# A change to a kernel

A Trainium2 kernel in raw Bass for eight cores. Each change is traced through the code before it is run; then its result is given, and at the end why.

## The inputs

The reference program's inputs, by name, type and shape, before any split over the cores:

~~~text
L0_attn_a_x: float32 [8, 2048, 1024]
L0_attn_a_Wq: float32 [1024, 1024]
L0_attn_a_Wk: float32 [1024, 1024]
L0_attn_a_Wv: float32 [1024, 1024]
L0_attn_b_norm1_w: float32 [1024]
L0_attn_b_Wq: float32 [1024, 1024]
L0_attn_b_Wk: float32 [1024, 1024]
L0_attn_b_Wv: float32 [1024, 1024]
L0_attn_b_beta_w: float32 [1024, 1]
L0_attn_b_beta_b: float32 [1]
L0_attn_b_Wo: float32 [1024, 1024]
L0_attn_b_alpha_logit: float32 [1024]
L0_attn_b_norm2_w: float32 [1024]
L0_attn_b_w_gate: float32 [1024, 2048]
L0_attn_b_w_up: float32 [1024, 2048]
L0_attn_b_w_down: float32 [2048, 1024]
L0_ffn_w_router: float32 [1024]
L0_ffn_W1: float32 [1024, 4096]
L0_ffn_b1: float32 [4096]
L0_ffn_W2: float32 [4096, 1024]
L0_ffn_b2: float32 [1024]
~~~

## The kernel

This version passes the check below. Parts that the changes do not touch are left out, as marked.

~~~python
import numpy as np
import ml_dtypes
from contextlib import ExitStack
import concourse.bass as bass
import concourse.mybir as mybir
from concourse.bass_utils import run_bass_kernel_spmd
F32 = mybir.dt.float32
BF16 = mybir.dt.bfloat16
I32 = mybir.dt.int32
AF = mybir.ActivationFunctionType
ALU = mybir.AluOpType
AX = mybir.AxisListType.X
BF = ml_dtypes.bfloat16
P = 128
B = 8
T = 2048
D = 1024
HID = 2048
FF = 4096
GAMMA = 0.96875
C2 = 256
NT = T // P
ND = D // P
# ... lines 24 to 34 stand in the diff
    c['ident32'] = np.eye(P, dtype=np.float32)
    c['ones32'] = np.ones((P, P), dtype=np.float32)
    jj = np.arange(P)[:, None]
    ii = np.arange(P)[None, :]
    c['mask_jle'] = (jj <= ii).astype(np.float32).astype(BF)
    c['mask_jlt'] = (jj < ii).astype(np.float32).astype(BF)
    c['eps_ln'] = np.full((P, 1), 1e-05, dtype=np.float32)
    c['eps_rms'] = np.full((P, 1), 1e-06, dtype=np.float32)
    mean_scale = [-1.0 if bi in DVE_STATS else -32.0 for bi in range(B)]
    c['mean_scale'] = np.tile(np.array(mean_scale, dtype=np.float32), (P, 1))
    return c
SIGNALS = [
    [('a_wv0', 16), ('ab_qmm', 8)],
    [('a_wv1', 16), ('ab_qev', 8)],
    [('a_wq', 16), ('ab_vecs', 80)],
    [('a_wk', 16), ('ab_wq_ld', 16)],
    [('a_wvsum_v', 1), ('ab_kev', 16)],
# ... lines 52 to 77 stand in the diff
    [('a_mmm', 8), ('ab_dldq', 128)],
    [('a_scan', 8), ('ab_dldv', 128)],
    [('a_prod', 16), ('ab_dGmm', 16)],
    [('a_xadd', 256), ('ab_wk_ld', 16)],
    [('ab_wv_ld', 16)],
    [('ab_wo_ld', 16)],
    [('ab_dVtr', 16)],
# ... lines 85 to 169 left out
    [('ld_c', 128)],
# ... lines 171 to 186 left out
class Mem:
    def __init__(self, nc, es):
        self.nc = nc
        self.es = es
    def sb(self, name, shape, dtype):
        return self.es.enter_context(self.nc.sbuf_tensor(name, list(shape), dtype))
    def ps(self, name, shape, dtype=F32):
        return self.es.enter_context(self.nc.psum_tensor(name, list(shape), dtype))
# ... lines 195 to 201 stand in the diff
        wD[nm] = nc.dram_tensor(nm, shape, F32, kind='ExternalInput').ap()
    cD = {}
    for nm, arr in consts.items():
        dt = BF16 if arr.dtype == BF else F32
        cD[nm] = nc.dram_tensor('c_' + nm, list(arr.shape), dt, kind='ExternalInput').ap()
    out = nc.dram_tensor('out', [T, D], F32, kind='ExternalOutput').ap()
    sel_dram = nc.dram_tensor('sel_dram', [T // 2, D], BF16)
    upd_dram = nc.dram_tensor('upd_dram', [T // 2, D], F32)
    y_dram = nc.dram_tensor('y_dram', [T, D], F32)
    q_dram = nc.dram_tensor('q_dram', [D, T], BF16)
    k_dram = nc.dram_tensor('k_dram', [T, D], BF16)
    vema_dram = nc.dram_tensor('vema_dram', [D, T], BF16)
    kv_scr = nc.dram_tensor('kv_scr', [2 * T, 2 * D], BF16)
# ... lines 215 to 223 stand in the diff
    for line in SIGNALS:
        h = b.es.enter_context(nc.semaphore(line[0][0]))
        base = 0
        for name, count in line:
            handles[name], bases[name], totals[name] = (h, base, count)
            base += count
    def sem(name):
        return handles[name]
    def at(name, count):
        return bases[name] + count
    def total(name):
        return totals[name]
    bc_reg = nc.gpsimd.alloc_register('bc_reg')
    x_tok = b.sb('x_tok', (P, NT * D), F32)
    cS = {}
    for nm, arr in consts.items():
        dt = BF16 if arr.dtype == BF else F32
        cS[nm] = b.sb('cs_' + nm, arr.shape, dt)
    st = {nm: b.sb('st_' + nm, (P, NT), F32) for nm in ['rstd', 'nmr']}
    bn12 = b.sb('st_bn12', (P, 12 * NT), F32)
    ag2 = b.sb('st_ag2', (P, 2 * NT), F32)
    yst = {nm: b.sb('yst_' + nm, (P, 129), F32) for nm in ['vsum']}
    yag = b.sb('yst_ag', (P, 256), F32)
    swv_tmp = b.sb('swv_tmp', (1, 1), F32)
    idx_tok = b.sb('idx_tok', (P, NT), I32)
    fb1_s = b.sb('fb1_s', (P, FF // P), F32)
# ... lines 250 to 262 stand in the diff
        return nc.alloc_sbuf_tensor_at(name, list(shape), dtype, offset=arena + int(kib * 1024))
    m_tok = at_kib('m_tok', (P, NT * D), BF16, 0)
    xln_fm = at_kib('xln_fm', (P, ND * T), BF16, 32)
    wbufA = at_kib('wbufA', (P, ND * D), BF16, 64)
    xb_buf_ = at_kib('xb_buf', (P, 2 * 2 * D), F32, 80)
    q_scr = xb_buf_[:, 0:T]
    prod_scr = xb_buf_[:, T:2 * T]
    tmp_buf_ = at_kib('tmp_buf', (P, 2 * 2 * D), F32, 96)
    rot_ = at_kib('rot', (P, 2 * D), BF16, 112)
    xln_rot = [rot_[:, 0:D], rot_[:, D:2 * D]]
    b2_bc = at_kib('b2_bc', (P, D), F32, 116)
    wvs_row = at_kib('wvs_row', (1, D), F32, 120)
# ... lines 275 to 297 left out
    fb2row = prod_scr[0:1, 0:D]
    rrow = wvs_row
    srow = q_scr[0:1, 0:T]
    def emit_attn_a():
        wv32 = at_kib('wv32', (P, ND * D), F32, 0)
        y_fm = at_kib('y_fm', (P, ND * T), BF16, 0)
# ... lines 304 to 320 stand in the diff
        yps = [es_ps.enter_context(nc.psum_tensor(f'yps{i}', [P, D], F32)) for i in range(2)]
        qps = es_ps.enter_context(nc.psum_tensor('qps', [P, D], F32))
        trq = es_ps.enter_context(nc.psum_tensor('trq', [P, D], BF16))
        try_ = es_ps.enter_context(nc.psum_tensor('try', [P, D], BF16))
        es_ps.close()
        es_ps = ExitStack()
# ... lines 327 to 343 stand in the diff
                s.dma_start(out=wv32[:, 4 * h * D:4 * (h + 1) * D].rearrange('p (k n) -> p k n', k=4),
                            in_=wD['aWv'].rearrange('(k p) n -> p k n', p=P)[:, 4 * h:4 * h + 4, :]).then_inc(sem(f'a_wv{h}'), 16)
# ... lines 346 to 355 stand in the diff
                            in_=x_all[bi:bi + 2, tt * P:(tt + 1) * P, :].rearrange('b p d -> p b d')).then_inc(sem(f'a_ld{k}'), 16)
        @blk.gpsimd
        def attn_a_gpsimd(g):
# ... lines 359 to 390 stand in the diff
            def stats(gi):
                js = [j for j in range(4) if 4 * (gi % 2) + j not in DVE_STATS]
                s.drain()
                for q, j in enumerate(js):
                    n = 4 * gi + j
                    u = unit_of(n)
                    s.wait_ge(sem(f'a_ld{u % NSLOT}'), at(f'a_ld{u % NSLOT}', 16 * (u // NSLOT + 1)))
                    s.activation(out=scr_s[:, q * D:(q + 1) * D], in_=x_tile(n), func=AF.Identity, scale=1.0 / (32.0 * D),
                                 accum_out=mv[:, 2 * n:2 * n + 1])
                s.drain()
                for q, j in enumerate(js):
                    n = 4 * gi + j
# ... lines 403 to 408 stand in the diff
                    s.drain()
                ii = s.activation(out=scr_s[:, dt % 3 * D:(dt % 3 + 1) * D], in_=wv32[:, dt * D:(dt + 1) * D], func=AF.Identity,
                                  accum_out=wvs_col[:, dt:dt + 1])
# ... lines 412 to 455 stand in the diff
                    t.wait_ge(sem('a_yev'), at('a_yev', tt))
                for dt in range(ND):
# ... lines 458 to 492 stand in the diff
                    t.wait_ge(sem('a_scan'), at('a_scan', c - 1))
                for nq in range(4):
                    for dt in range(ND):
                        ii = t.matmul(mps[c % 2][:, nq * 512:(nq + 1) * 512], lhsT=wk16[:, dt * D + c * P:dt * D + (c + 1) * P],
                                      rhs=y_fm[:, dt * T + nq * 512:dt * T + (nq + 1) * 512],
                                      start=(dt == 0), stop=(dt == ND - 1))
                ii.then_inc(sem('a_mmm'), 1)
        @blk.vector
        def attn_a_vector(v):
            v.wait_ge(sem('a_wv0'), at('a_wv0', 16))
# ... lines 503 to 562 stand in the diff
            v.tensor_reduce(out=wvs_mean, in_=qps[:, :], axis=AX, op=ALU.add)
            v.drain()
            v.tensor_scalar(out=wvs_mean, in0=wvs_mean, scalar1=-1.0 / D, scalar2=None, op0=ALU.mult)
            v.drain()
# ... lines 567 to 607 stand in the diff
                v.tensor_tensor_scan(out=sc[:, 1:T], data0=decay[:, 1:T], data1=mps[c % 2][:, 1:T], initial=0.0,
                                     op0=ALU.mult, op1=ALU.add).then_inc(sem('a_scan'), 1)
                v.drain()
                v.tensor_copy(sc[:, 0:1], sc[:, 1:2])
                v.drain()
                for side in range(2):
                    tt = c + side * (NT // 2)
                    v.tensor_tensor(out=x_tok[:, tt * D:(tt + 1) * D], in0=x_tok[:, tt * D:(tt + 1) * D],
                                    in1=sc[:, side::2], op=ALU.mult).then_inc(sem('a_prod'), 1)
    def bn_tile_hook(v, tt):
        v.drain()
        v.bn_stats(bn12[:, 12 * tt:12 * tt + 6], x_tok[:, tt * D:tt * D + 512])
        v.bn_stats(bn12[:, 12 * tt + 6:12 * tt + 12], x_tok[:, tt * D + 512:(tt + 1) * D])
    def emit_mod(inv, post_tile=None):
        V = f'v{inv}_'
        selv = sel_dram.ap()
        updv = upd_dram.ap()
        NQ4 = FF // D
        @blk.gpsimd
        def mod_gpsimd(g):
            g.wait_ge(sem('a_xadd'), at('a_xadd', total('a_xadd'))) if inv == 0 else (g.wait_ge(sem('ab_m_xadd'), at('ab_m_xadd', total('ab_m_xadd'))), g.wait_ge(sem('ab_pkadd'), at('ab_pkadd', total('ab_pkadd'))))
            g.dma_start(out=rrow[0:1, 0:D], in_=wD['f_router']).then_inc(sem(V + 'md_ldr'), 16)
            g.dma_start(out=w1buf[:, :].rearrange('p (k n) -> p k n', k=ND), in_=wD['fW1'].rearrange('(k p) n -> p k n', p=P)[:, :, 0:D]).then_inc(sem(V + 'md_ldw1'), 16)
            g.dma_start(out=w2buf[:, :].rearrange('p (k n) -> p k n', k=ND), in_=wD['fW2'].rearrange('(k p) n -> p k n', p=P)[:, 0:ND, :]).then_inc(sem(V + 'md_ldw2'), 16)
            if inv == 0:
                g.dma_start(out=fb1_s[:, :], in_=wD['fb1']).then_inc(sem('ld_fb1'), 16)
            g.dma_start(out=fb2row, in_=wD['fb2']).then_inc(sem(V + 'md_ldfb2'), 16)
# ... lines 635 to 638 left out
            for q in range(NQ4):
                if q + 1 < NQ4:
                    g.wait_ge(sem(V + 'h1_mm'), at(V + 'h1_mm', 8 * (q + 1)))
                    g.dma_start(out=w1buf[:, :].rearrange('p (k n) -> p k n', k=ND), in_=wD['fW1'].rearrange('(k p) n -> p k n', p=P)[:, :, (q + 1) * D:(q + 2) * D]).then_inc(sem(V + 'md_ldw1'), 16)
                for rt in range(8):
# ... lines 644 to 649 left out
                    if q > 0:
                        ii = g.dma_start(out=updv[rt * P:(rt + 1) * P, :], in_=stage_scr[par], accum_op=ALU.add)
# ... lines 652 to 654 left out
                if q + 1 < NQ4:
                    g.wait_ge(sem(V + 'h2_mm'), at(V + 'h2_mm', 8 * (q + 1)))
                    g.dma_start(out=w2buf[:, :].rearrange('p (k n) -> p k n', k=ND), in_=wD['fW2'].rearrange('(k p) n -> p k n', p=P)[:, (q + 1) * ND:(q + 2) * ND, :]).then_inc(sem(V + 'md_ldw2'), 16)
# ... lines 658 to 665 left out
        def mod_vector(v):
# ... lines 667 to 681 left out
            v.tensor_reduce(out=swv_tmp[0:1, 0:1], in_=rrow[0:1, :], axis=AX, op=ALU.add).then_inc(sem(V + 'sumr0'), 1)
# ... lines 683 to 712 left out
            v.tensor_scalar(out=msc_mw[:, :], in0=msc_rank[:, :], scalar1=float(T // 2), scalar2=None, op0=ALU.is_lt).then_inc(sem(V + 'rank'), 1)
# ... lines 714 to 767 left out
        def mod_scalar(s):
# ... lines 769 to 771 left out
            s.activation(out=st['rstd'][:, :], in_=st['rstd'][:, :], func=AF.Exp, scale=-0.5).then_inc(sem(V + 'rstd'), 1)
# ... lines 773 to 775 left out
            for tt in range(NT):
                if tt >= 2:
                    s.wait_ge(sem(f'{V}md_scat{(tt - 2) % 2}'), at(f'{V}md_scat{(tt - 2) % 2}', 16 * ((tt - 2) // 2 + 1)))
                s.activation(out=augb[tt % 2], in_=x_tok[:, tt * D:(tt + 1) * D], func=AF.Identity, scale=st['rstd'][:, tt:tt + 1], bias=st['nmr'][:, tt:tt + 1]).then_inc(sem(V + 'aug'), 1)
# ... lines 780 to 850 left out
        def mod_sync(s):
            s.wait_ge(sem(V + 'md_scat0'), at(V + 'md_scat0', total(V + 'md_scat0')))
            s.wait_ge(sem(V + 'md_scat1'), at(V + 'md_scat1', total(V + 'md_scat1')))
            s.dma_start(out=sel_tok[:, :].rearrange('p (c f) -> p c f', c=8), in_=sel_dram.ap().rearrange('(c p) f -> p c f', p=P)).then_inc(sem(V + 'md_selld'), 16)
# ... lines 855 to 897 left out
    ab_s1 = yag[:, 48:64]
# ... lines 899 to 908 left out
    def emit_attnb():
# ... lines 910 to 917 left out
        def attn_b_gpsimd(g):
            g.wait_ge(sem('v0_xadd'), at('v0_xadd', total('v0_xadd')))
            g.dma_start(out=n1w, in_=wD['b_n1']).then_inc(sem(V + 'vecs'), 16)
            g.dma_start(out=n2w, in_=wD['b_n2']).then_inc(sem(V + 'vecs'), 16)
            g.dma_start(out=alph, in_=wD['b_alpha']).then_inc(sem(V + 'vecs'), 16)
            g.dma_start(out=btw, in_=wD['b_betaw']).then_inc(sem(V + 'vecs'), 16)
            g.dma_start(out=swv_tmp[0:1, 0:1], in_=wD['b_betab']).then_inc(sem(V + 'vecs'), 16)
            g.dma_start(out=wbufA[:, :].rearrange('p (k n) -> p k n', k=ND), in_=wD['bWq'].rearrange('(k p) n -> p k n', p=P)).then_inc(sem(V + 'wq_ld'), 16)
# ... lines 926 to 933 left out
            g.dma_start(out=wbufA[:, :].rearrange('p (k n) -> p k n', k=ND), in_=wD['bWk'].rearrange('(k p) n -> p k n', p=P)).then_inc(sem(V + 'wk_ld'), 16)
            g.wait_ge(sem(V + 'kmm'), at(V + 'kmm', NT))
            g.dma_start(out=wbufA[:, :].rearrange('p (k n) -> p k n', k=ND), in_=wD['bWv'].rearrange('(k p) n -> p k n', p=P)).then_inc(sem(V + 'wv_ld'), 16)
            g.wait_ge(sem(V + 'vmm'), at(V + 'vmm', ND))
            g.dma_start(out=wbufA[:, :].rearrange('p (k n) -> p k n', k=ND), in_=wD['bWo'].rearrange('(k p) n -> p k n', p=P)).then_inc(sem(V + 'wo_ld'), 16)
            for k in range(NCK):
# ... lines 940 to 946 left out
                g.dma_start(out=kvscr[T + k * P:T + (k + 1) * P, :], in_=vtok_c[:, :]).then_inc(sem('ab_ovt'), 16)
# ... lines 948 to 958 left out
        def attn_b_vector(v):
# ... lines 960 to 978 left out
            v.tensor_scalar(out=ab_eb[:, :], in0=ab_asig[:, :], scalar1=-1.0, scalar2=1.0, op0=ALU.mult, op1=ALU.add).then_inc(sem(V + 'eb'), 1)
            hfm = xfm16[:, :].rearrange('p (dt t) -> p dt t', dt=ND)
            for tt in range(NT):
# ... lines 982 to 987 left out
                v.tensor_scalar(out=x_tok[:, tt * D:(tt + 1) * D], in0=x_tok[:, tt * D:(tt + 1) * D], scalar1=ab_s1[:, tt:tt + 1], scalar2=ab_nb[:, tt:tt + 1], op0=ALU.mult, op1=ALU.add).then_inc(sem(V + 'xl'), 1)
# ... lines 989 to 1096 left out
                        v.tensor_tensor(out=Mst[kp][:, 0:P], in0=cS['ident16'][:, :], in1=A2c[:, 0:P], op=ALU.subtract)
                        v.tensor_scalar(out=Mst[kp][:, P:C2], in0=A2c[:, P:C2], scalar1=-1.0, scalar2=None, op0=ALU.mult)
                        v.memset(Mst[kp][:, C2:C2 + P], 0.0)
                        v.tensor_tensor(out=Mst[kp][:, C2 + P:2 * C2], in0=cS['ident16'][:, :], in1=A2c[:, C2 + P:2 * C2], op=ALU.subtract)
# ... lines 1101 to 1110 left out
            for k in range(NCK):
# ... lines 1112 to 1149 left out
                for tm in range(2):
                    tt = 2 * k + tm
                    for nh in range(2):
                        src = psR[:, nh * 512:(nh + 1) * 512] if tm == 0 else psA[nh][:, 0:512]
                        v.tensor_tensor(out=x_tok[:, tt * D + nh * 512:tt * D + (nh + 1) * 512], in0=src, in1=x_tok[:, tt * D + nh * 512:tt * D + (nh + 1) * 512], op=ALU.add).then_inc(sem(V + 'dWo_ev'), 1)
        @blk.scalar
        def attn_b_scalar(s):
# ... lines 1157 to 1166 left out
            s.activation(out=ab_rstd[:, :], in_=ab_q2[:, :], func=AF.Exp, scale=-0.5).then_inc(sem(V + 'rstd'), 1)
# ... lines 1168 to 1178 left out
            for tt in range(NT):
# ... lines 1180 to 1182 left out
                s.activation(out=xln_rot[tt % 2], in_=x_tok[:, tt * D:(tt + 1) * D], func=AF.Identity, scale=asc[:, tt:tt + 1], bias=bsc[:, tt:tt + 1]).then_inc(sem(V + 'hem'), 1)
# ... lines 1184 to 1411 left out
        def attn_b_sync(s):
            for k in range(ND):
                s.wait_ge(sem(V + 'qev'), at(V + 'qev', k + 1))
                s.dma_start(out=q_dram[k * P:(k + 1) * P, :], in_=qkst[k % 2]).then_inc(sem(V + f'qst{k % 2}'), 16)
            for tt in range(NT):
                s.wait_ge(sem(V + 'kev'), at(V + 'kev', tt + 1))
                s.dma_start(out=k_dram[tt * P:(tt + 1) * P, :], in_=qkst[tt % 2][:, 0:1024]).then_inc(sem(V + f'kst{tt % 2}'), 16)
            for k in range(ND):
                s.wait_ge(sem(V + 'vscan'), at(V + 'vscan', k + 1))
                s.dma_start(out=vema_dram[k * P:(k + 1) * P, :], in_=qkst[k % 2]).then_inc(sem(V + f'vst{k % 2}'), 16)
# ... lines 1422 to 1427 left out
            for k in range(NCK):
# ... lines 1429 to 1436 left out
                s.dma_start(out=ktokP[k % 2].rearrange('p (tm d) -> p tm d', tm=2), in_=k_dram[k * C2:(k + 1) * C2, :].rearrange('(tm p) d -> p tm d', p=P)).then_inc(sem(V + 'dldk'), 16)
                s.dma_start(out=qP[k % 2].rearrange('p (dt t) -> p dt t', dt=ND), in_=q_dram[:, k * C2:(k + 1) * C2].rearrange('(dt p) t -> p dt t', p=P)).then_inc(sem(V + 'dldq'), 16)
                s.dma_start(out=vfmP[k % 2].rearrange('p (dt t) -> p dt t', dt=ND), in_=vema_dram[:, k * C2:(k + 1) * C2].rearrange('(dt p) t -> p dt t', p=P)).then_inc(sem(V + 'dldv'), 16)
# ... lines 1440 to 1447 left out
            for k in range(NCK):
# ... lines 1449 to 1462 left out
                s.dma_start(out=ktokS.rearrange('p (tm d) -> p tm d', tm=2), in_=k_dram[k * C2:(k + 1) * C2, :].rearrange('(tm p) d -> p tm d', p=P)).then_inc(sem('ab_ikt'), 16)
                s.dma_start(out=qS.rearrange('p (dt t) -> p dt t', dt=ND), in_=q_dram[:, k * C2:(k + 1) * C2].rearrange('(dt p) t -> p dt t', p=P)).then_inc(sem('ab_iq'), 16)
                s.dma_start(out=vtokS, in_=kvscr[T + k * P:T + (k + 1) * P, :]).then_inc(sem('ab_ivt'), 16)
# ... lines 1466 to 1470 left out
    def emit_mlp():
# ... lines 1472 to 1475 left out
        def mlp_vector(v):
# ... lines 1477 to 1487 left out
            v.tensor_tensor(out=ab_ms[:, :], in0=ab_ms[:, :], in1=ag2[:, 1::2], op=ALU.add).then_inc(sem(V + 'm_ms'), 1)
# ... lines 1489 to 1493 left out
            for fh in range(2):
# ... lines 1495 to 1501 left out
                for tb in range(NTB):
# ... lines 1503 to 1510 left out
                    for ttl in range(4):
# ... lines 1512 to 1514 left out
                        for nh in range(2):
                            src = psA[4 + ttl % 2][:, 0:512] if nh == 0 else psR[:, ttl % 2 * 512:ttl % 2 * 512 + 512]
                            v.tensor_tensor(out=x_tok[:, tt * D + nh * 512:tt * D + (nh + 1) * 512], in0=src, in1=x_tok[:, tt * D + nh * 512:tt * D + (nh + 1) * 512], op=ALU.add).then_inc(sem(V + 'm_xadd'), 1)
            v.drain()
            for tt in range(NT):
                v.wait_ge(sem(V + f'pk{tt % 2}'), at(V + f'pk{tt % 2}', 16 * (tt // 2 + 1)))
                v.drain()
                v.tensor_tensor(out=x_tok[:, tt * D:(tt + 1) * D], in0=pk_st[tt % 2], in1=x_tok[:, tt * D:(tt + 1) * D], op=ALU.add).then_inc(sem(V + 'pkadd'), 1)
                bn_tile_hook(v, tt)
        @blk.scalar
        def mlp_scalar(s):
# ... lines 1526 to 1528 left out
            s.activation(out=ab_rstd[:, :], in_=ab_rstd[:, :], func=AF.Exp, scale=-0.5).then_inc(sem(V + 'm_rstd'), 1)
            s.drain()
            for tt in range(NT):
                if tt >= 2:
                    s.wait_ge(sem(V + 'm_hev'), at(V + 'm_hev', 2 * (tt - 1)))
                s.activation(out=xln_rot[tt % 2], in_=x_tok[:, tt * D:(tt + 1) * D], func=AF.Identity, scale=ab_rstd[:, tt:tt + 1]).then_inc(sem(V + 'm_hem'), 1)
# ... lines 1535 to 1584 left out
        def mlp_gpsimd(g):
            for fh in range(2):
# ... lines 1587 to 1590 left out
                g.dma_start(out=wg_buf[:, :].rearrange('p (k n) -> p k n', k=ND), in_=wD['b_gate'].rearrange('(k p) n -> p k n', p=P)[:, :, fh * D:(fh + 1) * D]).then_inc(sem(V + f'wg{fh}'), 16)
# ... lines 1592 to 1596 left out
                g.dma_start(out=wu_buf[:, :].rearrange('p (k n) -> p k n', k=ND), in_=wD['b_up'].rearrange('(k p) n -> p k n', p=P)[:, :, fh * D:(fh + 1) * D]).then_inc(sem(V + f'wu{fh}'), 16)
# ... lines 1598 to 1602 left out
                g.dma_start(out=wd_buf[:, :].rearrange('p (k n) -> p k n', k=ND), in_=wD['b_down'].rearrange('(k p) n -> p k n', p=P)[:, fh * ND:(fh + 1) * ND, :]).then_inc(sem(V + f'wd{fh}'), 16)
        @blk.sync
        def mlp_sync(s):
            s.wait_ge(sem(V + 'm_xadd'), at(V + 'm_xadd', total(V + 'm_xadd')))
            s.wait_ge(sem(V + 'm_dmm'), at(V + 'm_dmm', total(V + 'm_dmm')))
            for tt in range(NT):
                if tt >= 2:
                    s.wait_ge(sem(V + 'pkadd'), at(V + 'pkadd', tt - 1))
                s.dma_start(out=pk_st[tt % 2], in_=y_dram[tt * P:(tt + 1) * P, :]).then_inc(sem(V + f'pk{tt % 2}'), 16)
# ... lines 1612 to 1617 left out
    def final_store(g):
        ov_ = out.rearrange('(tt p) d -> p tt d', p=P)
        xv_ = x_tok[:, :].rearrange('p (tt d) -> p tt d', tt=NT)
        for j in range(4):
            g.wait_ge(sem('v1_xadd'), at('v1_xadd', 4 * (j + 1)))
            g.dma_start(out=ov_[:, 4 * j:4 * j + 4, :], in_=xv_[:, 4 * j:4 * j + 4, :]).then_inc(sem('st_out'), 16)
        g.wait_ge(sem('st_out'), at('st_out', total('st_out')))
_CACHE = {}
def kernel(L0_attn_a_x, L0_attn_a_Wq, L0_attn_a_Wk, L0_attn_a_Wv, L0_attn_b_norm1_w, L0_attn_b_Wq, L0_attn_b_Wk, L0_attn_b_Wv, L0_attn_b_beta_w, L0_attn_b_beta_b, L0_attn_b_Wo, L0_attn_b_alpha_logit, L0_attn_b_norm2_w, L0_attn_b_w_gate, L0_attn_b_w_up, L0_attn_b_w_down, L0_ffn_w_router, L0_ffn_W1, L0_ffn_b1, L0_ffn_W2, L0_ffn_b2):
    x = np.ascontiguousarray(np.asarray(L0_attn_a_x, dtype=np.float32))
    consts = build_consts()
# ... lines 1629 to 1641 stand in the diff
~~~

## The check

Each version is built for the chip and then run in the instruction-level simulator with its race detector on. The run must end, and the outputs must be finite and agree with the reference within bounds. A version can fail by a data race, a semaphore race, a deadlock, NaN or inf, wrong values, a read of memory that it has not written, or a refusal by the build. The simulator fills memory that was never written with NaN and refuses most reads of bytes that still belong to an earlier tile. The race detector takes semaphore waits and drains, with what follows from them, as order. Queue order serves between TensorE's matmuls and transposes, except in the row-tile case below; on another engine it does not order a compute instruction's write after an earlier compute instruction's read, whatever the distance. It also counts as data races, when nothing orders them, two engines on one PSUM bank and 32-partition quadrant, reads included; two matmuls from different row tiles of one tiling mode into one bank and quadrant; and two Pool instructions in which different Q7 cores both read or both write the same 16 partitions, the cores being counted from each operand's start partition. A wait on an engine's compute instruction covers its earlier compute instructions. Most reads of SBUF or PSUM bytes last written under another tensor's name are refused, padding included.

## Change 1, to the kernel above

~~~diff
--- before.py
+++ after.py
@@ -24,11 +24,10 @@
 NDC = T // C2
 GELU_A = float(2.0 * np.sqrt(2.0 / np.pi))
 GELU_C = 0.044715
-DVE_STATS = (3, 7)
-DVE_ROWS = (6, 7)
+DVE_STATS = (0, 4)
 NGRP = 2 * NT
 NUNIT = 4 * NT
-NSLOT = 6
+NSLOT = 8
 def build_consts():
     c = {}
     c['ident16'] = np.eye(P, dtype=np.float32).astype(BF)
@@ -52,26 +51,26 @@
     [('a_wvsum_s', 1), ('ab_m_dmm', 32)],
     [('a_wvdiag', 1), ('ab_pkadd', 16)],
     [('a_wvmm', 1), ('ab_m_xadd', 64)],
-    [('a_ld0', 176), ('ab_dWo_mm', 8)],
-    [('a_ld1', 176), ('ab_dKtr', 16)],
-    [('a_ld2', 176), ('ab_dKtr_ev', 16)],
-    [('a_ld3', 176), ('ab_bev', 1)],
-    [('a_ld4', 160), ('ab_kss', 16)],
-    [('a_ld5', 160), ('ab_krec', 16)],
-    [('a_ownld', 128), ('ab_park', 64)],
-    [('a_ownvar', 8), ('ab_kssm', 16)],
-    [('a_ownrstd', 8), ('ab_s1', 1)],
-    [('a_ownnmr', 8), ('ab_q2v', 1)],
+    [('a_ld0', 128), ('ab_dWo_mm', 8)],
+    [('a_ld1', 128), ('ab_dKtr', 16)],
+    [('a_ld2', 128), ('ab_dKtr_ev', 16)],
+    [('a_ld3', 128), ('ab_bev', 1)],
+    [('a_ld4', 128), ('ab_kss', 16)],
+    [('a_ld5', 128), ('ab_krec', 16)],
+    [('ab_park', 64)],
+    [('a_ld6', 128), ('ab_kssm', 16)],
+    [('a_ld7', 128), ('ab_s1', 1)],
+    [('ab_q2v', 1)],
     [('a_ownln', 16), ('ab_asig', 1)],
     [('a_owntr', 16), ('ab_eb', 1)],
     [('a_ownev', 16), ('ab_xl', 16)],
-    [('a_qmm', 32), ('ab_qst0', 64)],
-    [('a_qev', 32), ('ab_qst1', 64)],
+    [('a_qmm', 16), ('ab_qst0', 64)],
+    [('a_qev', 16), ('ab_qst1', 64)],
     [('a_stat', 32), ('ab_kst0', 128)],
     [('a_coef', 32), ('ab_kst1', 128)],
-    [('a_diag', 32), ('ab_btwn', 1)],
-    [('a_ymm', 32), ('ab_bbmm', 1)],
-    [('a_rows', 16), ('ab_bsig', 1)],
+    [('a_diag', 128), ('ab_btwn', 1)],
+    [('a_ymm', 64), ('ab_bbmm', 1)],
+    [('ab_bsig', 1)],
     [('a_ysum', 16), ('ab_vst0', 64)],
     [('a_ytr', 16), ('ab_vst1', 64)],
     [('a_yev', 16), ('ab_dldk', 128)],
@@ -195,7 +194,6 @@
 def build_nc():
     consts = build_consts()
     nc = bass.Bass('TRN2', target_bir_lowering=False)
-    x_own = nc.dram_tensor('x_own', [T, D], F32, kind='ExternalInput').ap()
     x_all = nc.dram_tensor('x_all', [B, T, D], F32, kind='ExternalInput').ap()
     wD = {}
     for nm, shape in [('aWq', [D, D]), ('aWk', [D, D]), ('aWv', [D, D]), ('f_router', [1, D]), ('fW1', [D, FF]), ('fb1', [P, FF // P]), ('fW2', [FF, D]), ('fb2', [1, D]), ('b_n1', [P, D // P]), ('bWq', [D, D]), ('bWk', [D, D]), ('bWv', [D, D]), ('b_betaw', [P, D // P]), ('b_betab', [1, 1]), ('bWo', [D, D]), ('b_alpha', [P, D // P]), ('b_n2', [P, D // P]), ('b_gate', [D, HID]), ('b_up', [D, HID]), ('b_down', [HID, D])]:
@@ -215,9 +213,9 @@
     es = ExitStack()
     with es:
         b = Mem(nc, es)
-        emit(b, consts, cD, wD, x_own, x_all, out, sel_dram, upd_dram, y_dram, q_dram, k_dram, vema_dram, kv_scr)
+        emit(b, consts, cD, wD, x_all, out, sel_dram, upd_dram, y_dram, q_dram, k_dram, vema_dram, kv_scr)
     return nc
-def emit(b, consts, cD, wD, x_own, x_all, out, sel_dram, upd_dram, y_dram, q_dram, k_dram, vema_dram, kv_scr):
+def emit(b, consts, cD, wD, x_all, out, sel_dram, upd_dram, y_dram, q_dram, k_dram, vema_dram, kv_scr):
     nc = b.nc
     blk = b.es.enter_context(nc.Block())
     handles, bases, totals = ({}, {}, {})
@@ -250,13 +248,13 @@
     mv = b.sb('a_mv', (P, 2 * B * NT), F32)
     dotw = b.sb('a_dotw', (P, B * NT), F32)
     coef = b.sb('a_coef', (P, B * NT), F32)
-    inv4 = b.sb('a_inv4', (P, 8), F32)
+    inv4 = b.sb('a_inv4', (P, 4), F32)
     aw8 = b.sb('a_aw8', (P, 2 * B), F32)
     nbias = b.sb('a_nbias', (P, NT), F32)
-    obn = b.sb('a_obn', (P, 24), F32)
-    oag = b.sb('a_oag', (P, 4), F32)
-    orst = b.sb('a_orst', (P, 2), F32)
-    onmr = b.sb('a_onmr', (P, 2), F32)
+    orst = b.sb('a_orst', (P, NT), F32)
+    onmr = b.sb('a_onmr', (P, NT), F32)
+    nmean = b.sb('a_nmean', (P, NT), F32)
+    inv8 = b.sb('a_inv8', (P, B * NT), F32)
     sbn = b.sb('a_sbn', (P, 12), F32)
     arena = (nc.sbuf_base + 31) // 32 * 32
     def at_kib(name, shape, dtype, kib):
@@ -304,17 +302,16 @@
         wq16 = at_kib('wq16', (P, ND * D), BF16, 32)
         wk16 = at_kib('wk16', (P, ND * D), BF16, 32)
         ring = at_kib('ring', (P, 2 * NSLOT * D), F32, 48)
+        wvd = at_kib('wvd', (P, D), F32, 32)
         s_fm = at_kib('s_fm', (P, 2 * T), F32, 64)
         decay = at_kib('decay', (P, T), F32, 80)
-        wvs_bc = at_kib('wvs_bc', (P, D), F32, 96)
-        own = at_kib('own', (P, 2 * D), F32, 100)
-        ownln = at_kib('ownln', (P, 2 * D), BF16, 108)
-        ownfm = at_kib('ownfm', (P, D), BF16, 112)
-        ysum = at_kib('ysum', (P, D), F32, 114)
-        y16 = at_kib('y16', (P, D), BF16, 118)
-        scr_s = at_kib('scr_s', (P, 3 * D), BF16, 118 + 10)
-        scr_v = at_kib('scr_v', (P, 2 * D), BF16, 120)
-        diag = at_kib('diag', (P, 2 * 4 * P), F32, 124)
+        wvs_bc = at_kib('wvs_bc', (P, D), F32, 112)
+        ownln = at_kib('ownln', (P, D), BF16, 116)
+        ownfm = at_kib('ownfm', (P, D), BF16, 118)
+        y16 = at_kib('y16', (P, D), BF16, 120)
+        scr_v = at_kib('scr_v', (P, 2 * D), BF16, 122)
+        diag = at_kib('diag', (P, B * P), F32, 126)
+        scr_s = at_kib('scr_s', (P, 3 * D), BF16, 130)
         wvs_col = yag[:, 0:ND]
         wvs_mean = yag[:, ND:ND + 1]
         es_ps = ExitStack()
@@ -327,17 +324,13 @@
         mps = [es_ps.enter_context(nc.psum_tensor(f'mps{i}', [P, T], F32)) for i in range(2)]
         es_ps.close()
         y_fm3 = y_fm[:, :].rearrange('p (dt t) -> p dt t', dt=ND)
-        own_v = x_own.rearrange('(tt p) d -> p tt d', p=P)
         def x_tile(n):
             slot = n % (2 * NSLOT)
             return ring[:, slot * D:(slot + 1) * D]
         def unit_of(n):
             return n // 2
-        def diag_of(g, j):
-            at_ = (g % 2) * 4 + j
-            return diag[:, at_ * P:(at_ + 1) * P]
-        def rows_on_pe(g):
-            return 4 if g % 2 == 0 else 2
+        def diag_of(n):
+            return diag[:, n % B * P:(n % B + 1) * P]
         @blk.sync
         def attn_a_sync(s):
             for h in range(2):
@@ -346,10 +339,9 @@
             for u in range(NUNIT):
                 if u >= NSLOT:
                     old = u - NSLOT
-                    if old % 4 == 3:
-                        s.wait_ge(sem('a_rows'), at('a_rows', old // 4 + 1))
-                    else:
-                        s.wait_ge(sem('a_ymm'), at('a_ymm', old // 2 + 1))
+                    s.wait_ge(sem('a_ymm'), at('a_ymm', old + 1))
+                    if old % 4 == 0:
+                        s.wait_ge(sem('a_ownln'), at('a_ownln', old // 4 + 1))
                 tt, bi = u // 4, 2 * (u % 4)
                 k = u % NSLOT
                 s.dma_start(out=ring[:, 2 * k * D:2 * (k + 1) * D].rearrange('p (q d) -> p q d', q=2),
@@ -359,32 +351,25 @@
             g.reg_mov(bc_reg, T // 2 - 1)
             for nm in consts:
                 g.dma_start(out=cS[nm][:, :], in_=cD[nm]).then_inc(sem('ld_c'), 16)
-            g.dma_start(out=own[:, :].rearrange('p (q d) -> p q d', q=2), in_=own_v[:, 0:2, :]).then_inc(sem('a_ownld'), 16)
-            g.wait_ge(sem('a_wv1'), at('a_wv1', 16))
+            g.wait_ge(sem('a_wvmm'), at('a_wvmm', 1))
             g.dma_start(out=wq16[:, :].rearrange('p (k n) -> p k n', k=ND),
                         in_=wD['aWq'].rearrange('(k p) n -> p k n', p=P)).then_inc(sem('a_wq'), 16)
-            for tt in range(NT):
-                for gi in (2 * tt, 2 * tt + 1):
-                    g.wait_ge(sem('a_coef'), at('a_coef', gi + 1))
-                    if gi >= 2:
-                        g.wait_ge(sem('a_ymm'), at('a_ymm', gi - 1))
-                    for j in range(rows_on_pe(gi)):
-                        ii = g.tensor_scalar(out=diag_of(gi, j), in0=cS['ident32'][:, :],
-                                             scalar1=coef[:, 4 * gi + j:4 * gi + j + 1], scalar2=1.0, op0=ALU.mult, op1=ALU.mult)
-                    ii.then_inc(sem('a_diag'), 1)
-                if tt + 1 < NT // 2:
-                    g.wait_ge(sem('a_ownln'), at('a_ownln', 2 * (tt + 1)))
-                    g.dma_start(out=own[:, :].rearrange('p (q d) -> p q d', q=2),
-                                in_=own_v[:, 2 * tt + 2:2 * tt + 4, :]).then_inc(sem('a_ownld'), 16)
-                if tt == NT // 2:
-                    g.wait_ge(sem('a_qmm'), at('a_qmm', 2 * NT))
-                    g.dma_start(out=wk16[:, :].rearrange('p (k n) -> p k n', k=ND),
-                                in_=wD['aWk'].rearrange('(k p) n -> p k n', p=P)).then_inc(sem('a_wk'), 16)
+            for gi in range(NGRP):
+                g.wait_ge(sem('a_coef'), at('a_coef', gi + 1))
+                for j in range(4):
+                    n = 4 * gi + j
+                    if gi >= 2 and j % 2 == 0:
+                        g.wait_ge(sem('a_ymm'), at('a_ymm', unit_of(n - B) + 1))
+                    g.tensor_scalar(out=diag_of(n), in0=cS['ident32'][:, :], scalar1=coef[:, n:n + 1], scalar2=1.0,
+                                    op0=ALU.mult, op1=ALU.mult).then_inc(sem('a_diag'), 1)
+            g.wait_ge(sem('a_qmm'), at('a_qmm', NT))
+            g.dma_start(out=wk16[:, :].rearrange('p (k n) -> p k n', k=ND),
+                        in_=wD['aWk'].rearrange('(k p) n -> p k n', p=P)).then_inc(sem('a_wk'), 16)
             for i in range(NT):
                 c, side = divmod(i, 2)
                 tt = c + side * (NT // 2)
                 g.wait_ge(sem('a_prod'), at('a_prod', i + 1))
-                g.dma_start(out=x_tok[:, tt * D:(tt + 1) * D], in_=x_own[tt * P:(tt + 1) * P, :],
+                g.dma_start(out=x_tok[:, tt * D:(tt + 1) * D], in_=x_all[0, tt * P:(tt + 1) * P, :],
                             accum_op=ALU.add).then_inc(sem('a_xadd'), 16)
         @blk.scalar
         def attn_a_scalar(s):
@@ -403,6 +388,22 @@
                     ii = s.activation(out=scr_s[:, q * D:(q + 1) * D], in_=x_tile(n), func=AF.Square, scale=-1.0 / 32.0,
                                       bias=mv[:, 2 * n:2 * n + 1], accum_out=mv[:, 2 * n + 1:2 * n + 2])
                 ii.then_inc(sem('a_stat'), 1)
+            def own_norm(tt):
+                s.wait_ge(sem('a_coef'), at('a_coef', 2 * tt + 1))
+                s.activation(out=orst[:, tt:tt + 1], in_=inv8[:, B * tt:B * tt + 1], func=AF.Sqrt)
+                s.drain()
+                s.activation(out=onmr[:, tt:tt + 1], in_=nmean[:, tt:tt + 1], func=AF.Identity, scale=orst[:, tt:tt + 1])
+                s.drain()
+                if tt >= 1:
+                    s.wait_ge(sem('a_owntr'), at('a_owntr', tt))
+                s.activation(out=ownln[:, :], in_=x_tile(B * tt), func=AF.Identity, scale=orst[:, tt:tt + 1],
+                             bias=onmr[:, tt:tt + 1]).then_inc(sem('a_ownln'), 1)
+            def q_evict(tt):
+                s.wait_ge(sem('a_qmm'), at('a_qmm', tt + 1))
+                for h in range(2):
+                    ii = s.activation(out=x_tok[:, tt * D + h * 512:tt * D + (h + 1) * 512],
+                                      in_=qps[:, h * 512:(h + 1) * 512], func=AF.Identity)
+                ii.then_inc(sem('a_qev'), 1)
             s.wait_ge(sem('a_wv1'), at('a_wv1', 16))
             for dt in range(4, ND):
                 if dt == ND - 1:
@@ -412,44 +413,51 @@
             ii.then_inc(sem('a_wvsum_s'), 1)
             for tt in range(NT):
                 stats(2 * tt)
-                if tt < NT // 2:
-                    s.wait_ge(sem('a_ownvar'), at('a_ownvar', tt + 1))
-                    s.wait_ge(sem('ld_c'), at('ld_c', total('ld_c')))
-                    s.activation(out=orst[:, :], in_=oag[:, 1::2], func=AF.Ln, bias=cS['eps_ln'][:, :])
-                    s.drain()
-                    s.activation(out=orst[:, :], in_=orst[:, :], func=AF.Exp, scale=-0.5).then_inc(sem('a_ownrstd'), 1)
-                    s.wait_ge(sem('a_ownnmr'), at('a_ownnmr', tt + 1))
-                    for q in range(2):
-                        if tt >= 1:
-                            s.wait_ge(sem('a_owntr'), at('a_owntr', 2 * (tt - 1) + q + 1))
-                        s.activation(out=ownln[:, q * D:(q + 1) * D], in_=own[:, q * D:(q + 1) * D], func=AF.Identity,
-                                     scale=orst[:, q:q + 1], bias=onmr[:, q:q + 1]).then_inc(sem('a_ownln'), 1)
                 stats(2 * tt + 1)
-                if tt < NT // 2:
-                    for i in range(4):
-                        to, h = 2 * tt + i // 2, i % 2
-                        s.wait_ge(sem('a_qmm'), at('a_qmm', 4 * tt + i + 1))
-                        s.activation(out=x_tok[:, to * D + h * 512:to * D + (h + 1) * 512],
-                                     in_=qps[:, h * 512:(h + 1) * 512], func=AF.Identity).then_inc(sem('a_qev'), 1)
+                if tt >= 1:
+                    q_evict(tt - 1)
+                own_norm(tt)
+            q_evict(NT - 1)
         @blk.tensor
         def attn_a_tensor(t):
             t.wait_ge(sem('ld_c'), at('ld_c', total('ld_c')))
             t.wait_ge(sem('a_wvdiag'), at('a_wvdiag', 1))
             for dt in range(ND):
-                ii = t.matmul(qps[:, dt * P:(dt + 1) * P], lhsT=cS['ones32'][:, :], rhs=ysum[:, dt * P:(dt + 1) * P],
+                ii = t.matmul(qps[:, dt * P:(dt + 1) * P], lhsT=cS['ones32'][:, :], rhs=wvd[:, dt * P:(dt + 1) * P],
                               start=True, stop=True)
             ii.then_inc(sem('a_wvmm'), 1)
             def y_rows(gi):
                 tt = gi // 2
-                t.wait_ge(sem('a_diag'), at('a_diag', gi + 1))
                 if gi % 2 == 0 and tt >= 2:
                     t.wait_ge(sem('a_ysum'), at('a_ysum', tt - 1))
-                for j in range(rows_on_pe(gi)):
-                    bi = 4 * (gi % 2) + j
+                for j in range(4):
+                    n = 4 * gi + j
+                    t.wait_ge(sem('a_diag'), at('a_diag', n + 1))
                     for h in range(2):
-                        ii = t.matmul(yps[tt % 2][:, h * 512:(h + 1) * 512], lhsT=diag_of(gi, j),
-                                      rhs=x_tile(4 * gi + j)[:, h * 512:(h + 1) * 512], start=(bi == 0), stop=(bi == 5))
-                ii.then_inc(sem('a_ymm'), 1)
+                        ii = t.matmul(yps[tt % 2][:, h * 512:(h + 1) * 512], lhsT=diag_of(n),
+                                      rhs=x_tile(n)[:, h * 512:(h + 1) * 512], start=(n % B == 0), stop=(n % B == B - 1))
+                    if j % 2 == 1:
+                        ii.then_inc(sem('a_ymm'), 1)
+            def own_project(tt):
+                t.wait_ge(sem('a_ownln'), at('a_ownln', tt + 1))
+                if tt >= 1:
+                    t.wait_ge(sem('a_ownev'), at('a_ownev', tt))
+                for dt in range(ND):
+                    ii = t.transpose(out=trq[:, dt * P:(dt + 1) * P], in_=ownln[:, dt * P:(dt + 1) * P],
+                                     identity=cS['ident16'][:, :])
+                ii.then_inc(sem('a_owntr'), 1)
+                if tt == 0:
+                    t.wait_ge(sem('a_wq'), at('a_wq', 16))
+                    t.wait_ge(sem('a_coef'), at('a_coef', 1))
+                else:
+                    t.wait_ge(sem('a_qev'), at('a_qev', tt))
+                t.wait_ge(sem('a_ownev'), at('a_ownev', tt + 1))
+                for h in range(2):
+                    for dt in range(ND):
+                        ii = t.matmul(qps[:, h * 512:(h + 1) * 512], lhsT=ownfm[:, dt * P:(dt + 1) * P],
+                                      rhs=wq16[:, dt * D + h * 512:dt * D + (h + 1) * 512],
+                                      start=(dt == 0), stop=(dt == ND - 1))
+                ii.then_inc(sem('a_qmm'), 1)
             def y_transpose(tt):
                 t.wait_ge(sem('a_ysum'), at('a_ysum', tt + 1))
                 if tt >= 1:
@@ -458,35 +466,17 @@
                     ii = t.transpose(out=try_[:, dt * P:(dt + 1) * P], in_=y16[:, dt * P:(dt + 1) * P],
                                      identity=cS['ident16'][:, :])
                 ii.then_inc(sem('a_ytr'), 1)
-            for tt in range(NT):
+            y_rows(0)
+            for tt in range(1, NT):
+                y_rows(2 * tt - 1)
+                own_project(tt - 1)
+                y_transpose(tt - 1)
                 y_rows(2 * tt)
-                if tt >= 1:
-                    y_transpose(tt - 1)
-                if tt < NT // 2:
-                    if tt == 0:
-                        t.wait_ge(sem('a_wq'), at('a_wq', 16))
-                    for q in range(2):
-                        i = 2 * tt + q
-                        t.wait_ge(sem('a_ownln'), at('a_ownln', i + 1))
-                        if i >= 1:
-                            t.wait_ge(sem('a_ownev'), at('a_ownev', i))
-                        for dt in range(ND):
-                            ii = t.transpose(out=trq[:, dt * P:(dt + 1) * P],
-                                             in_=ownln[:, q * D + dt * P:q * D + (dt + 1) * P], identity=cS['ident16'][:, :])
-                        ii.then_inc(sem('a_owntr'), 1)
-                        t.wait_ge(sem('a_ownev'), at('a_ownev', i + 1))
-                        for h in range(2):
-                            if i >= 1:
-                                t.wait_ge(sem('a_qev'), at('a_qev', 2 * (i - 1) + h + 1))
-                            for dt in range(ND):
-                                ii = t.matmul(qps[:, h * 512:(h + 1) * 512], lhsT=ownfm[:, dt * P:(dt + 1) * P],
-                                              rhs=wq16[:, dt * D + h * 512:dt * D + (h + 1) * 512],
-                                              start=(dt == 0), stop=(dt == ND - 1))
-                            ii.then_inc(sem('a_qmm'), 1)
-                y_rows(2 * tt + 1)
+            y_rows(2 * NT - 1)
+            own_project(NT - 1)
             y_transpose(NT - 1)
             t.wait_ge(sem('a_yev'), at('a_yev', NT))
-            t.wait_ge(sem('a_qev'), at('a_qev', 2 * NT))
+            t.wait_ge(sem('a_qev'), at('a_qev', NT))
             t.wait_ge(sem('a_wk'), at('a_wk', 16))
             for c in range(ND):
                 if c >= 2:
@@ -503,60 +493,62 @@
             for dt in range(4):
                 ii = v.tensor_reduce(out=wvs_col[:, dt:dt + 1], in_=wv32[:, dt * D:(dt + 1) * D], axis=AX, op=ALU.add)
             ii.then_inc(sem('a_wvsum_v'), 1)
-            def own_stats(o):
-                v.wait_ge(sem('a_ownld'), at('a_ownld', 16 * (o + 1)))
-                for q in range(2):
-                    for h in range(2):
-                        v.bn_stats(obn[:, 12 * q + 6 * h:12 * q + 6 * h + 6], own[:, q * D + h * 512:q * D + (h + 1) * 512])
-                v.drain()
-                if o >= 1:
-                    v.wait_ge(sem('a_ownln'), at('a_ownln', 2 * o))
-                for q in range(2):
-                    ii = v.bn_aggr(oag[:, 2 * q:2 * q + 2], obn[:, 12 * q:12 * q + 12])
-                ii.then_inc(sem('a_ownvar'), 1)
             def tiles(gi):
                 for j in range(4):
                     n = 4 * gi + j
                     u = unit_of(n)
                     v.wait_ge(sem(f'a_ld{u % NSLOT}'), at(f'a_ld{u % NSLOT}', 16 * (u // NSLOT + 1)))
-                    v.scalar_tensor_tensor(out=scr_v[:, j % 2 * D:(j % 2 + 1) * D], in0=x_tile(n), scalar=1.0, in1=wvs_bc[:, :], op0=ALU.mult, op1=ALU.mult,
-                                           accum_out=dotw[:, n:n + 1])
+                    v.scalar_tensor_tensor(out=scr_v[:, j % 2 * D:(j % 2 + 1) * D], in0=x_tile(n), scalar=1.0, in1=wvs_bc[:, :],
+                                           op0=ALU.mult, op1=ALU.mult, accum_out=dotw[:, n:n + 1])
                     if 4 * (gi % 2) + j in DVE_STATS:
                         v.bn_stats(sbn[:, 0:6], x_tile(n)[:, 0:512])
                         v.bn_stats(sbn[:, 6:12], x_tile(n)[:, 512:1024])
-                        v.drain()
-                        v.bn_aggr(mv[:, 2 * n:2 * n + 2], sbn[:, :])
                     elif j == 1:
                         v.drain()
+                        v.bn_aggr(mv[:, 8 * gi:8 * gi + 2], sbn[:, :])
                 v.drain()
             def coefs(gi):
                 c0 = 4 * gi
                 v.wait_ge(sem('a_stat'), at('a_stat', gi + 1))
                 v.tensor_scalar(out=inv4[:, 0:4], in0=mv[:, 2 * c0 + 1:2 * c0 + 8:2], scalar1=1e-05, scalar2=None, op0=ALU.add)
-                v.drain()
-                v.reciprocal(out=inv4[:, 4:8], in_=inv4[:, 0:4])
-                v.drain()
-                v.tensor_tensor(out=coef[:, c0:c0 + 4], in0=dotw[:, c0:c0 + 4], in1=inv4[:, 4:8],
+                if gi % 2 == 0:
+                    tt = gi // 2
+                    v.tensor_scalar(out=nmean[:, tt:tt + 1], in0=mv[:, 2 * c0:2 * c0 + 1], scalar1=-1.0, scalar2=None, op0=ALU.mult)
+                v.drain()
+                v.reciprocal(out=inv8[:, c0:c0 + 4], in_=inv4[:, 0:4])
+                v.drain()
+                v.tensor_tensor(out=coef[:, c0:c0 + 4], in0=dotw[:, c0:c0 + 4], in1=inv8[:, c0:c0 + 4],
                                 op=ALU.mult).then_inc(sem('a_coef'), 1)
                 v.drain()
+            def mean_term(tt):
+                c0 = B * tt
+                v.tensor_tensor(out=aw8[:, 0:B], in0=coef[:, c0:c0 + B], in1=cS['mean_scale'][:, :], op=ALU.mult)
+                v.drain()
+                v.scalar_tensor_tensor(out=aw8[:, B:2 * B], in0=mv[:, 2 * c0:2 * c0 + 16:2], scalar=1.0, in1=aw8[:, 0:B],
+                                       op0=ALU.mult, op1=ALU.mult, accum_out=nbias[:, tt:tt + 1])
+            def own_evict(tt):
+                v.wait_ge(sem('a_owntr'), at('a_owntr', tt + 1))
+                if tt >= 1:
+                    v.wait_ge(sem('a_qmm'), at('a_qmm', tt))
+                v.tensor_copy(ownfm[:, :], trq[:, :]).then_inc(sem('a_ownev'), 1)
             def y_finish(tt):
-                v.wait_ge(sem('a_ymm'), at('a_ymm', 2 * tt + 2))
+                v.wait_ge(sem('a_ymm'), at('a_ymm', 4 * (tt + 1)))
                 if tt >= 1:
                     v.wait_ge(sem('a_ytr'), at('a_ytr', tt))
+                v.drain()
                 for h in range(2):
-                    ii = v.scalar_tensor_tensor(out=y16[:, h * 512:(h + 1) * 512], in0=yps[tt % 2][:, h * 512:(h + 1) * 512],
-                                                scalar=nbias[:, tt:tt + 1], in1=ysum[:, h * 512:(h + 1) * 512],
-                                                op0=ALU.add, op1=ALU.add)
+                    ii = v.tensor_scalar(out=y16[:, h * 512:(h + 1) * 512], in0=yps[tt % 2][:, h * 512:(h + 1) * 512],
+                                         scalar1=nbias[:, tt:tt + 1], scalar2=None, op0=ALU.add)
                 ii.then_inc(sem('a_ysum'), 1)
             def y_evict(tt):
                 v.wait_ge(sem('a_ytr'), at('a_ytr', tt + 1))
                 v.tensor_copy(y_fm3[:, :, tt * P:(tt + 1) * P],
                               try_[:, :].rearrange('p (dt t) -> p dt t', dt=ND)).then_inc(sem('a_yev'), 1)
-            own_stats(0)
             v.wait_ge(sem('a_wvsum_s'), at('a_wvsum_s', 1))
             v.wait_ge(sem('ld_c'), at('ld_c', total('ld_c')))
+            v.drain()
             for dt in range(ND):
-                ii = v.tensor_scalar(out=ysum[:, dt * P:(dt + 1) * P], in0=cS['ident32'][:, :], scalar1=wvs_col[:, dt:dt + 1],
+                ii = v.tensor_scalar(out=wvd[:, dt * P:(dt + 1) * P], in0=cS['ident32'][:, :], scalar1=wvs_col[:, dt:dt + 1],
                                      scalar2=None, op0=ALU.mult)
             ii.then_inc(sem('a_wvdiag'), 1)
             v.wait_ge(sem('a_wvmm'), at('a_wvmm', 1))
@@ -567,41 +559,21 @@
             v.tensor_scalar(out=wvs_bc[:, :], in0=qps[:, :], scalar1=wvs_mean, scalar2=None, op0=ALU.add)
             v.drain()
             for tt in range(NT):
-                if 1 <= tt < NT // 2:
-                    own_stats(tt)
                 tiles(2 * tt)
+                coefs(2 * tt)
                 if tt >= 1:
+                    own_evict(tt - 1)
                     y_finish(tt - 1)
-                coefs(2 * tt)
-                if tt < NT // 2:
-                    v.wait_ge(sem('a_ownrstd'), at('a_ownrstd', tt + 1))
-                    v.scalar_tensor_tensor(out=onmr[:, :], in0=oag[:, 0::2], scalar=-1.0, in1=orst[:, :],
-                                           op0=ALU.mult, op1=ALU.mult).then_inc(sem('a_ownnmr'), 1)
                 tiles(2 * tt + 1)
-                if tt < NT // 2:
-                    v.wait_ge(sem('a_owntr'), at('a_owntr', 2 * tt + 1))
-                    if tt >= 1:
-                        v.wait_ge(sem('a_qmm'), at('a_qmm', 4 * tt))
-                    v.tensor_copy(ownfm[:, :], trq[:, :]).then_inc(sem('a_ownev'), 1)
                 if tt >= 1:
                     y_evict(tt - 1)
                 coefs(2 * tt + 1)
-                c0 = B * tt
-                v.tensor_tensor(out=aw8[:, 0:B], in0=coef[:, c0:c0 + B], in1=cS['mean_scale'][:, :], op=ALU.mult)
-                v.tensor_scalar(out=ysum[:, :], in0=x_tile(c0 + 6), scalar1=coef[:, c0 + 6:c0 + 7], scalar2=None, op0=ALU.mult)
-                v.drain()
-                v.scalar_tensor_tensor(out=aw8[:, B:2 * B], in0=mv[:, 2 * c0:2 * c0 + 16:2], scalar=1.0, in1=aw8[:, 0:B],
-                                       op0=ALU.mult, op1=ALU.mult, accum_out=nbias[:, tt:tt + 1])
-                v.scalar_tensor_tensor(out=ysum[:, :], in0=x_tile(c0 + 7), scalar=coef[:, c0 + 7:c0 + 8], in1=ysum[:, :],
-                                       op0=ALU.mult, op1=ALU.add).then_inc(sem('a_rows'), 1)
-                v.drain()
-                if tt < NT // 2:
-                    v.wait_ge(sem('a_owntr'), at('a_owntr', 2 * tt + 2))
-                    v.wait_ge(sem('a_qmm'), at('a_qmm', 4 * tt + 2))
-                    v.tensor_copy(ownfm[:, :], trq[:, :]).then_inc(sem('a_ownev'), 1)
-            v.memset(decay[:, :], GAMMA)
+                mean_term(tt)
+            own_evict(NT - 1)
             y_finish(NT - 1)
             y_evict(NT - 1)
+            v.memset(decay[:, :], GAMMA)
+            v.drain()
             for c in range(ND):
                 sc = s_fm[:, (c % 2) * T:(c % 2 + 1) * T]
                 v.wait_ge(sem('a_mmm'), at('a_mmm', c + 1))
@@ -1629,13 +1601,13 @@
     if 'nc' not in _CACHE:
         _CACHE['nc'] = build_nc()
     nc = _CACHE['nc']
-    common = {'x_all': x, 'aWq': np.ascontiguousarray(L0_attn_a_Wq, dtype=np.float32), 'aWk': np.ascontiguousarray(L0_attn_a_Wk, dtype=np.float32), 'aWv': np.ascontiguousarray(L0_attn_a_Wv, dtype=np.float32), 'f_router': np.ascontiguousarray(L0_ffn_w_router, dtype=np.float32).reshape(1, D), 'fW1': np.ascontiguousarray(L0_ffn_W1, dtype=np.float32), 'fb1': np.ascontiguousarray(np.asarray(L0_ffn_b1, dtype=np.float32).reshape(FF // P, P).T), 'fW2': np.ascontiguousarray(L0_ffn_W2, dtype=np.float32), 'fb2': np.ascontiguousarray(L0_ffn_b2, dtype=np.float32).reshape(1, D), 'b_n1': np.ascontiguousarray(np.asarray(L0_attn_b_norm1_w, dtype=np.float32).reshape(D // P, P).T), 'bWq': np.ascontiguousarray(L0_attn_b_Wq, dtype=np.float32), 'bWk': np.ascontiguousarray(L0_attn_b_Wk, dtype=np.float32), 'bWv': np.ascontiguousarray(L0_attn_b_Wv, dtype=np.float32), 'b_betaw': np.ascontiguousarray(np.asarray(L0_attn_b_beta_w, dtype=np.float32).reshape(D // P, P).T), 'b_betab': np.ascontiguousarray(L0_attn_b_beta_b, dtype=np.float32).reshape(1, 1), 'bWo': np.ascontiguousarray(L0_attn_b_Wo, dtype=np.float32), 'b_alpha': np.ascontiguousarray(np.asarray(L0_attn_b_alpha_logit, dtype=np.float32).reshape(D // P, P).T), 'b_n2': np.ascontiguousarray(np.asarray(L0_attn_b_norm2_w, dtype=np.float32).reshape(D // P, P).T), 'b_gate': np.ascontiguousarray(L0_attn_b_w_gate, dtype=np.float32), 'b_up': np.ascontiguousarray(L0_attn_b_w_up, dtype=np.float32), 'b_down': np.ascontiguousarray(L0_attn_b_w_down, dtype=np.float32)}
+    common = {'aWq': np.ascontiguousarray(L0_attn_a_Wq, dtype=np.float32), 'aWk': np.ascontiguousarray(L0_attn_a_Wk, dtype=np.float32), 'aWv': np.ascontiguousarray(L0_attn_a_Wv, dtype=np.float32), 'f_router': np.ascontiguousarray(L0_ffn_w_router, dtype=np.float32).reshape(1, D), 'fW1': np.ascontiguousarray(L0_ffn_W1, dtype=np.float32), 'fb1': np.ascontiguousarray(np.asarray(L0_ffn_b1, dtype=np.float32).reshape(FF // P, P).T), 'fW2': np.ascontiguousarray(L0_ffn_W2, dtype=np.float32), 'fb2': np.ascontiguousarray(L0_ffn_b2, dtype=np.float32).reshape(1, D), 'b_n1': np.ascontiguousarray(np.asarray(L0_attn_b_norm1_w, dtype=np.float32).reshape(D // P, P).T), 'bWq': np.ascontiguousarray(L0_attn_b_Wq, dtype=np.float32), 'bWk': np.ascontiguousarray(L0_attn_b_Wk, dtype=np.float32), 'bWv': np.ascontiguousarray(L0_attn_b_Wv, dtype=np.float32), 'b_betaw': np.ascontiguousarray(np.asarray(L0_attn_b_beta_w, dtype=np.float32).reshape(D // P, P).T), 'b_betab': np.ascontiguousarray(L0_attn_b_beta_b, dtype=np.float32).reshape(1, 1), 'bWo': np.ascontiguousarray(L0_attn_b_Wo, dtype=np.float32), 'b_alpha': np.ascontiguousarray(np.asarray(L0_attn_b_alpha_logit, dtype=np.float32).reshape(D // P, P).T), 'b_n2': np.ascontiguousarray(np.asarray(L0_attn_b_norm2_w, dtype=np.float32).reshape(D // P, P).T), 'b_gate': np.ascontiguousarray(L0_attn_b_w_gate, dtype=np.float32), 'b_up': np.ascontiguousarray(L0_attn_b_w_up, dtype=np.float32), 'b_down': np.ascontiguousarray(L0_attn_b_w_down, dtype=np.float32)}
     for nm, arr in consts.items():
         common['c_' + nm] = np.ascontiguousarray(arr)
     in_maps = []
     for c in range(B):
         m = dict(common)
-        m['x_own'] = np.ascontiguousarray(x[c])
+        m['x_all'] = np.ascontiguousarray(np.concatenate([x[c:c + 1], x[:c], x[c + 1:]]))
         in_maps.append(m)
     res = run_bass_kernel_spmd(nc, in_maps, core_ids=list(range(B)))
     return np.stack([np.asarray(res.results[c]['out']) for c in range(B)], axis=0)
~~~

### Trace

1. Hunks in order.
- Constants: `DVE_STATS=(0,4)`, `DVE_ROWS` gone, `NSLOT=8`.
- SIGNALS: `a_ld0..7` at 128 each, the own-load signals dropped, `a_qmm`/`a_qev` 16, `a_diag` 128, `a_ymm` 64, `a_rows` gone.
- `x_own` removed. Small tiles: `obn`, `oag` out; `nmean`, `inv8` in; `orst`, `onmr` widened.
- `diag_of(n)` uses n%8.
- Sync: slot reuse waits on `a_ymm` and `a_ownln`.
- Pool: `wq16` after `a_wvmm`, one diag per row, `wk16` after the loop, accumulate from `x_all[0]`.
- Scalar: `own_norm`, `q_evict`. PE: all eight rows, `own_project`, new order.
- Vector: tiles, coefs, `mean_term`, evictions, `decay` memset moved. Host: own batch rotated to index 0.

2. Totals. 64 units over 8 slots give 8 loads of 16, which is 128. `a_ymm` increments on odd j: 2 per group, 32 groups, 64. `a_diag`: 4*32=128. `a_ownln`, `a_owntr`, `a_ownev`, `a_qmm`, `a_qev`: 16 each. All match the table, so the `ab_` bases are right.

3. Arena overlaps. Ring is 2*8*1024*4 = 64 KiB: 48..112. `wvs_bc` 112..116, `ownln` ..118, `ownfm` ..120, `y16` ..122, `scr_v` ..126, `diag` 4 KiB ..130, `scr_s` 6 KiB ..136. None overlap. `wvd` 32..36 lies under `wq16` 32..48. Does the wq DMA overwrite it early? Pool has `g.wait_ge(sem('a_wvmm'), at('a_wvmm', 1))`, which follows the PE reads of `wvd`.

4. Space in bytes with 32-byte rounding. `x_tok` 65536; consts 256+512+512+256+256+32+32+32=1888; st 128; bn12 768; ag2 128; vsum 544; yag 1024; swv 32; idx 64; fb1 128; mv 1024; dotw 512; coef 512; inv4 32; aw8 64; nbias 64; orst, onmr, nmean 192; inv8 512; sbn 64. Sum 73216. Arena 136 KiB = 139264. Total 212480, against about 208 KiB = 212992. Lines 275 to 297 may hold tiles ending higher; they are left out. The base grew by 512 bytes, so this remains a small risk.

5. Loads and ring reuse. u=8 (slot 0) waits `a_ymm` 1 and, as old%4==0, `a_ownln` 1. Readers of unit 0 are PE (`a_ymm`), Vector dot and bn (before coef, which precedes diag, which precedes PE), Scalar stats (`a_stat` before coef) and Scalar `own_norm` (`a_ownln`). u=63 has old=55 and waits `a_ymm` 56. Every reader is covered. The prior load of the slot was waited on by those readers, so `a_ld` never has two loads in flight.

6. `x_tile(B*tt)` read in `own_norm`: does Scalar wait for the load? `stats(2*tt)` waits for n=8tt+1, which shares unit 4tt. Closed by that wait.

7. Stats. Vector takes j=0 of each group, Scalar takes j=1,2,3, so `scr_s` with 3 slots suffices. `bn_aggr(mv[:, 8 * gi:8 * gi + 2]` equals 2n for n=4gi. It comes after the drain at j=1, so `sbn` is settled. `scr_v` slot 0 is rewritten at j=2 after that drain, and slot 1 at j=3 after it too, since the j=1 dot precedes the drain. The trailing `v.drain()` covers the next group. `mean_scale` becomes -1 for 0 and 4, else -32, matching Scalar's mean/32.

8. coefs. `inv4` is rewritten long after its reader drained. `nmean` reads a mean settled by the tiles drain. `inv8` to `coef` is separated by a drain. `own_norm` waits `a_coef` 2tt+1, which covers the earlier `inv8` and `nmean` writes. Sqrt(1/(var+1e-5)) is rstd; bias is -mean*rstd. Drains stand between Sqrt, the product and the use. The Trainium skill's ScalarE page puts measured sqrt error at 58 ULP, which is negligible here. `ownln` is rewritten only after `a_owntr` tt.

9. Diag. n=8 reuses slot 0: j=0 waits `a_ymm` unit_of(0)+1=1, which covers rows 0 and 1; j=2 waits 2. n=127 rewrites the slot of n=119 (unit 59), and j=2 waits 60. PE waits `a_diag` n+1. `ident32` is covered because `a_coef` follows Vector's `ld_c` wait.

10. PSUM. `yps` occupies 4 banks, `qps` 2, `trq` 1, `try` 1: eight. `own_project(0)` writes `qps` after `a_coef` 1, and Vector's reads of `qps` for `wvs_bc` come earlier in its queue with drains, so they are covered. Later passes wait `a_qev` tt, whose increment sits on the second half. `trq` waits `a_ownev` tt. `yps[tt%2]` waits `a_ysum` tt-1. Start is at n%8==0 per half bank and stop at 7; nothing else starts in those banks.

11. Is there a cycle? At tt=1 Scalar does stats(2), stats(3), q_evict(0), needing `a_qmm` 1. PE does y_rows(0), y_rows(1), own_project(0), needing `a_ownln` 1 (Scalar, tt=0) and `a_ownev` 1. Vector's own_evict(0) comes after coefs(2), which needs `a_stat` 3, signalled before q_evict(0). y_finish(0) needs `a_ymm` 4: done before own_project(0). y_transpose(0) needs `a_ysum` 1, y_evict(0) needs `a_ytr` 1, coefs(3) needs `a_stat` 4: fine.
At tt=8, loads 32..35 need y_rows(12), y_rows(13) and `a_ownln` 7. y_rows(12) follows own_project(5), needing `a_ownev` 6 (Vector tt=6) and `a_qev` 5 (Scalar tt=5). All lie earlier.
Tail: own_project(15) needs `a_qev` 15 from q_evict(14), which precedes own_norm(15). own_evict(15), y_finish(15) and y_evict(15) follow PE's order. q_evict(15) needs `a_qmm` 16. It drains out.

12. y_finish and mean_term. `aw8` is separated by a drain from coef and from its second use. `nbias` is read after y_finish's `v.drain()`. `y16` waits `a_ytr`. `ownfm` waits `a_qmm` tt. The removed `ysum` term is replaced by rows 6 and 7 on PE, so the sum is complete.

13. `decay` at 80..88 and `s_fm` at 64..80 lie on ring bytes. Slot 8 (80..84) holds x_tile(120), read by Scalar in own_norm(15). Is memset ordered after it? `own_evict(NT - 1)` waits `a_owntr` 16, which follows `a_ownln` 16. PE reads are closed by `a_ymm` 64 in y_finish(15). Vector's own reads were drained. The added `v.drain()` orders memset before the scan.

14. `mps` overlays all banks. PE waits `a_yev` 16 (Vector has read `yps`, `trq` and `try` by then) and `a_qev` 16. `y_fm` over `wv32`: Scalar's reads end at `a_wvsum_s`, waited by Vector. `wk16` over `wq16` waits `a_qmm` 16 on Pool.

15. Host. Each core rotates its own batch to index 0. The sum over batches is unaffected by order, and own rows are n=8tt. `x_all[0, ...]` is F32 into F32, issued from Pool with accumulate, as that queue allows. `x_tok` q values reach Vector through PE's `a_qev` wait and `a_mmm`.

16. Weighing. No fault is established. The riskiest new access is the memset over ring slot 8 while Scalar may read it, closed by the `a_owntr` wait in `own_evict(NT - 1)`. The forecast is a pass.

Verdict before the run: it passes the check (chance of passing: 84 in 100).

### Result

The version passed the check. It also gave the right result on a Trainium2 chip.

## Why change 1 passed

A near version failed with a data race:

~~~text
RaceCondition: Single-core race (core 0)
READ(yst_ag) without proper synchronization with prior op WRITE(yst_ag) which is DVE instruction #1, but this READ is only synchronized with DVE instructions through #0.
Prior Instruction I-2276 : DVE TensorReduce out=[dt.float32@yst_ag_set:[[256, 128], [1, 1]]] in=[dt.float32@wv32_52_set:[[8192, 128], [1, 1024]]] op=AluOpType.add axis=AxisListType.X 
[cut]
~~~

From that version to this one:

~~~diff
--- before.py
+++ after.py
@@ -547,4 +547,5 @@
             v.wait_ge(sem('a_wvsum_s'), at('a_wvsum_s', 1))
             v.wait_ge(sem('ld_c'), at('ld_c', total('ld_c')))
+            v.drain()
             for dt in range(ND):
                 ii = v.tensor_scalar(out=wvd[:, dt * P:(dt + 1) * P], in0=cS['ident32'][:, :], scalar1=wvs_col[:, dt:dt + 1],
~~~

The easiest place to break was the start of the Vector stream. Four `tensor_reduce` calls write `wvs_col`, which is `yag[:, 0:ND]` and so lies in `yst_ag`. The diagonal build then reads `scalar1=wvs_col[:, dt:dt + 1]` on the same engine.

The old kernel called `own_stats(0)` between them, and its `v.drain()` happened to order the reductions before the reads. This change removes that call. The two waits left do not replace it: `a_wvsum_s` is raised by Scalar and covers only Scalar's columns, and `ld_c` covers the constant loads. No printed line waits on `a_wvsum_v`. The new `v.drain()` after those waits closes the gap.

The near version differs by exactly that line. Its message gives a READ of `yst_ag` not ordered after a WRITE, DVE instruction #1, a `TensorReduce` from `wv32`. The reader is not named; it is likely a `tensor_scalar` that builds `wvd`.

The deciding rule is the checker's, shown by the message: queue order alone does not order this read after the write. The Trainium skill's VectorE page also says the pipeline DRAIN does not make a same-engine read-after-write safe. It found one intervening op enough in its measured case, so harm on a chip from the near version is unclear, and no chip run of it is shown.

The trace in hindsight. The forecast was right, but the trace never tested the pair that the near version broke. Steps 3 and 14 treat the bytes of `wvd` and `wv32`, and no step asks what orders the `wvs_col` reductions before the `wvd` build once `own_stats(0)` and its drain are gone. Step 16 names the `decay` memset as the riskiest access instead.

Step 10 is false in "per half bank": each 512-column fp32 half of `yps` is 2048 bytes, one whole bank.

The 73216-byte base, the 212480-byte total and unit 59 for row 119 recount correctly. The space sum in step 4 rested on left-out lines 275 to 297; the pass settles that doubt.

To carry over. When a change removes a block of Vector work that contains a drain, list the writes before it and the reads after it on that engine, and find the drain or own-engine semaphore wait that still orders each pair.
